# A change to a kernel

A Trainium2 kernel in raw Bass. Each change is traced through the code before it is run; then its result is given, and at the end why.

## The inputs

From the reference program:

~~~python
kernel_name = 'mk_gnn_preln_d2_gnn_r16_6fbc54'
~~~

The reference program's inputs, by name, type and shape:

~~~text
x: float32 [6250, 64]
src: int32 [200000]
dst: int32 [200000]
edge_attr_16: float32 [200000, 16]
L0_gnn_Wl1: float32 [64, 64]
L0_gnn_Wr1: float32 [64, 64]
L0_gnn_a1: float32 [4, 16]
L0_gnn_b1: float32 [64]
L0_gnn_Wl2: float32 [64, 64]
L0_gnn_Wr2: float32 [64, 64]
L0_gnn_a2: float32 [4, 16]
L0_gnn_b2: float32 [64]
L0_gnn_Wl3: float32 [64, 64]
L0_gnn_Wr3: float32 [64, 64]
L0_gnn_a3: float32 [4, 16]
L0_gnn_b3: float32 [64]
L1_gnn_W_edge: float32 [64, 16]
L1_gnn_b_edge: float32 [64]
L1_gnn_W1: float32 [64, 64]
L1_gnn_b1: float32 [64]
L1_gnn_gamma: float32 [64]
L1_gnn_beta: float32 [64]
L1_gnn_W2: float32 [64, 64]
L1_gnn_b2: float32 [64]
~~~

## The kernel

This version passes the check below. Parts that the changes do not touch are left out, as marked.

~~~python
from contextlib import ExitStack
import numpy as np
import concourse.bass as bass
from concourse import mybir
ALU = mybir.AluOpType
ACT = mybir.ActivationFunctionType
# ... lines 7 to 12 stand in the diff
N, C, H, O = 6250, 64, 4, 16
E, KE = 200000, 16
LAYERS = 3
G = 16
# ... lines 17 to 32 stand in the diff
HALF = HO // 2 + 1
V = H * HO
TW = C + H
WW = TW + C
ROW = V + H
# ... lines 38 to 44 left out
def build(nc, t):
    with ExitStack() as ctx:
        def sb(name, shape, dt=F32):
            return ctx.enter_context(nc.sbuf_tensor("sb_" + name, shape, dt))
        def sem(name):
            return ctx.enter_context(nc.semaphore(name))
        def two(name):
            return [sem(f"{name}{k}") for k in range(2)]
        xl_table = nc.dram_tensor("xl_table", (NB, TW), F32, kind="Internal").ap()
        xr_table = nc.dram_tensor("xr_table", (NB, C), F32, kind="Internal").ap()
        marks = nc.dram_tensor("marks", (EP + NB, C), F32, kind="Internal").ap()
        state_rows = nc.dram_tensor("state_rows", (EP + 1 + P, ROW), F32, kind="Internal").ap()
        agg_rows = nc.dram_tensor("agg_rows", (EP + 1 + P, C), F32, kind="Internal").ap()
# ... lines 58 to 72 stand in the diff
        ranks_i = sb("ranks_i", [P, 2, B], I32)
# ... lines 74 to 80 stand in the diff
        dst_before_i = wide[:, B * SR + J:B * SR + 2 * J].bitcast(I32)
# ... lines 82 to 102 stand in the diff
        w_gat = sb("w_gat", [C, LAYERS, WW])
        wa = sb("wa", [C, LAYERS, C])
# ... lines 105 to 137 left out
        xl = sb("xl", [P, 2, G, TW])
# ... lines 139 to 143 left out
        lr = sb("lr", [P, G, C])
        e_in = sb("e_in", [P, 2, H, G1])
# ... lines 146 to 156 stand in the diff
        v_heads = v_turn[:, 0:C, :].rearrange("p (o h) g -> p g h o", h=H)
        v_denom = v_turn[:, C:V, :]
        v_lin = v_in[:, 0:C, :]
        lin_run = s_run[:, 0:C, :]
        zT = wide[0:C, 0:NB]
        uT = wide[0:C, NB:2 * NB]
        pG = ctx.enter_context(nc.psum_tensor("pG", [P, 4, 512], F32))
        pT, pP = pG[:, 0:2, :], pG[:, 2:4, :]
        pB = ctx.enter_context(nc.psum_tensor("pB", [P, 2048], F32))
        xr = pB[:, 0:C * G].rearrange("p (c g) -> p c g", g=G)
        at = C * G
        f_flat = pB[:, at:at + HALF * H * G1]
        f_half = f_flat.rearrange("p (o h g) -> p o h g", h=H, g=G1)
        at += HALF * H * G1
        w_turn = pB[:, at:at + H * G].rearrange("p (h g) -> p h g", h=H)
        a_turn = pB[:, at + H * G:at + H * G + C]
        pE = pB[:, 0:1024]
        same_half = pB[:, C * G:C * G + C // 2 * G1]
# ... lines 175 to 178 left out
        s_zero, s_filled, s_wblk0 = sem("zeros_ready"), sem("tables_zeroed"), sem("w_blk_zeroed")
# ... lines 180 to 189 left out
        s_hT, s_hTc, s_pp, s_xlxr = sem("h_turned"), sem("hT_copied"), sem("xlxr_product"), sem("xlxr_copied")
        s_tab_l, s_tab_r = sem("xl_table_out"), sem("xr_table_out")
# ... lines 192 to 198 stand in the diff
        s_idx, s_mark, s_xl = two("idx_in"), two("mark_in"), two("xl_gathered")
        s_passed = sem("waits_passed")
# ... lines 201 to 208 stand in the diff
        s_rarg, s_rexp, s_rsc, s_rback = sem("run_args"), sem("run_exps"), sem("run_scans"), sem("run_carries_back")
# ... lines 210 to 222 left out
        def chain(eng, signal, base=0):
            count = [0]
            def done(ins):
                count[0] += 1
                ins.then_inc(signal, 1)
            def last():
                eng.wait_ge(signal, base + count[0])
            return done, last, count
        K_TURN, K_ENDS, K_NODE = 5, 11, 4 * GROUPS
        block = ctx.enter_context(nc.Block())
        @block.sync
        def _(sp):
# ... lines 235 to 269 left out
            for k in range(2):
                sp.dma_start(code[k], codes[k, :].partition_broadcast(P)).then_inc(s_code[k], 16)
# ... lines 272 to 278 stand in the diff
                             marks_runs[:, bass.ds(turn * (G * C), G * C)]).then_inc(s_mark[k], 16)
            def load_attr(turn, k):
                sp.dma_start(attr[:, k, :], t["attr_t"][bass.ds(turn, 1)].rearrange("a p q -> (a p) q")).then_inc(s_attr[k], 16)
# ... lines 282 to 288 stand in the diff
                    sp.wait_ge(s_xr, turn_all + 1)
# ... lines 290 to 317 stand in the diff
                    load_code(2 * i + (4 + k), k)
# ... lines 319 to 326 stand in the diff
                    for k in range(2):
                        attention_loads(l * TURNS + 2 * i + k, l * PAIRS + i, 2 * i + (2 + k), k, False, False)
# ... lines 329 to 340 stand in the diff
                    sp.wait_ge(s_pg[1], 2 * i + (LAYERS * TURNS + k + 1))
                    load_hot(2 * i + (2 + k), k)
# ... lines 343 to 345 left out
            for g in range(GROUPS):
                sl = slice(g * GB, (g + 1) * GB)
# ... lines 348 to 351 left out
        def _(pool):
# ... lines 353 to 364 left out
            def turn_gathers(use, k, blocks):
                pool.wait_ge(s_used[k], use)
                pool.wait_ge(s_idx[k], (use + 1) * 16)
                pool.sem_inc(s_passed, 1)
                for j in blocks:
                    gather(xl[:, k, j, :], xl_table, idx[:, k, j:j + 1]).then_inc(s_xl[k], 16)
            with pool.Fori(0, LAYERS) as l:
# ... lines 372 to 388 left out
                pool.sem_inc(s_passed, 1)
# ... lines 390 to 402 stand in the diff
            pool.wait_ge(s_mend, LAYERS + 1)
# ... lines 404 to 413 left out
        def _(pe):
# ... lines 415 to 420 left out
            def pe_gather(copied, q, k):
                pe.wait_ge(s_rows[q], copied)
# ... lines 423 to 432 stand in the diff
                    pe.wait_ge(s_h, l * GROUPS + (g + 1))
                    pe.wait_ge(s_hTc, l * GROUPS + g)
                    pe.sem_inc(s_passed, 1)
                    for i in range(GB):
                        product = pe.transpose(place(pT, i)[0:C, :], h[:, g * GB + i, :], ident[:, :])
# ... lines 438 to 441 left out
                    for i in range(GB):
                        product = pe.matmul(product_place(i), hT[:, i, :], w_gat[:, bass.ds(l, 1), :].rearrange("c a w -> c (a w)"),
                                            start=True, stop=True)
                    product.then_inc(s_pp, 1)
                pe.wait_ge(s_parts, (l + 1) * GROUPS)
# ... lines 447 to 458 stand in the diff
                pe.transpose(pT[0:V, 0, 0:P], fin_s[:, :], ident[:, :])
                pe.transpose(pT[0:V, 0, P:2 * P], fin_m[:].rearrange("p o h -> p (o h)"), ident[:, :]).then_inc(s_finT, 1)
# ... lines 461 to 469 left out
            pe.sem_inc(s_passed, 1)
            with pe.Fori(0, PAIRS) as i:
                for k in range(2):
# ... lines 473 to 480 stand in the diff
                    for q in range(2):
                        product = pe.matmul(pE[:, q * 512:(q + 1) * 512], attr[:, k, q * P:(q + 1) * P], w_blk[:, :],
# ... lines 483 to 502 left out
            for g in range(GROUPS):
# ... lines 504 to 506 left out
                for i in range(GB):
                    b = g * GB + i
                    product = pe.matmul(pT[:, i // 4, (i % 4) * P:(i % 4) * P + C], zT[:, b * P:(b + 1) * P], w2t[:, :],
                                        start=True, stop=True)
                product.then_inc(s_o, 1)
        @block.scalar
        def _(act):
# ... lines 514 to 520 stand in the diff
                act.dma_start(table[ZERO_ROW + 1:ZERO_ROW + 1 + P, :], zeros[:, 0:width]).then_inc(s_filled, 16)
            with act.Fori(0, J * C // (B * C)) as i:
                act.dma_start(marks_runs[:, bass.ds(i * (B * C), B * C)], zeros[:, 0:B * C]).then_inc(s_filled, 16)
            act.wait_ge(s_std, 1)
            act.activation(stat[:, 2, :], stat[:, 1, :], ACT.Sqrt).then_inc(s_std, 1)
            def rows_copied(selected, used, q, k):
                act.wait_ge(s_sel[q], selected)
                act.wait_ge(s_used[k], used)
                lo, hi = SHARES[q]
                copy(xl[:, k, GD + lo:GD + hi, :], pG[:, lo:hi, 0:TW]).then_inc(s_rows[q], 1)
            def turn_masks(turn, k):
                copy(pick_turn[:, k], pick[:, :, bass.ds(turn * GE, GE)]).then_inc(s_mask, 1)
            def spread_same(scanned, turn):
                act.wait_ge(s_xr, scanned)
                copy(same_c[:, :, 1:G], same[:, bass.ds(turn, 1), 2:G1].to_broadcast([P, C, G - 1])).then_inc(s_same, 1)
            def spread_neg(turn):
                copy(neg_h[:, :, :], neg[:, bass.ds(turn, 1), :].to_broadcast([P, H, G1])).then_inc(s_e_carried, 1)
# ... lines 538 to 586 stand in the diff
                    copy(hT[:, 4:GB, :], pT[0:C, 1, 0:3 * P].rearrange("p (i q) -> p i q", i=3)).then_inc(s_hTc, 1)
                    act.wait_ge(s_pp, l * GROUPS + (g + 1))
                    for lo, both in ((0, pG[:, 2, 0:3 * WW]), (3, pG[:, 3, 0:3 * WW]), (6, pB[:, 0:WW])):
                        both = both.rearrange("p (i q) -> p i q", q=WW)
                        n = both.shape[1]
                        copy(XL[:, g * GB + lo:g * GB + lo + n, :], both[:, :, 0:TW])
                        ins = copy(XR[:, g * GB + lo:g * GB + lo + n, :], both[:, :, TW:WW])
                    ins.then_inc(s_xlxr, 1)
                act.wait_ge(s_masks, 1)
                act.wait_ge(s_start, l + 1)
                spread_same(l * TURNS, 0)
# ... lines 598 to 619 stand in the diff
                use = i + LAYERS * PAIRS
                turn = 2 * i + k
                turn_all = 2 * i + (k + LAYERS * TURNS)
                act.wait_ge(s_sel[0], turn_all)
# ... lines 624 to 645 stand in the diff
                copy(zT[:, (g * GB + 4) * P:(g + 1) * GB * P], pT[0:C, 1, 0:3 * P]).then_inc(s_zTc, 1)
                act.wait_ge(s_u, g + 1)
                for half, (lo, n) in enumerate(((0, 4), (4, 3))):
                    ins = act.activation(uT[:, (g * GB + lo) * P:(g * GB + lo + n) * P], pP[0:C, half, 0:n * P],
# ... lines 650 to 662 left out
        def _(dve):
            tt, ts, cp, red = dve.tensor_tensor, dve.tensor_scalar, dve.tensor_copy, dve.tensor_reduce
            def over(ap, n):
                return ap.unsqueeze(len(ap.shape)).to_broadcast(list(ap.shape) + [n])
# ... lines 667 to 669 left out
            def layernorm(dst, src, std_before, done, last):
# ... lines 671 to 676 left out
                ts(stat[:, 1, :], stat[:, 1, :], 1.0 / C, EPS, ALU.mult, ALU.add).then_inc(s_std, 1)
                dve.wait_ge(s_std, std_before + 2)
# ... lines 679 to 685 stand in the diff
            dve.memset(same[:, :, 0:1], 0.0)
# ... lines 687 to 770 left out
            done(tt(ranks_f[:, 3, :], ranks_f[:, 3, :], ranks_f[:, 1, :], ALU.subtract)); last()
            done(tt(ranks_f[:, 3, :], ranks_f[:, 3, :], ranks_f[:, 2, :], ALU.mult)); last()
            tt(first_edge[:, :], ranks_f[:, 1, :], ranks_f[:, 3, :], ALU.add).then_inc(s_index, 1)
# ... lines 774 to 785 stand in the diff
                dve.sem_inc(s_passed, 1)
                dve.wait_ge(s_pg[q], gathered)
                dve.sem_inc(s_passed, 1)
                lo, hi = SHARES[q]
                mask = [pick_turn[:, k, stage, lo:hi] for stage in range(3)]
                rows = pG[:, lo:hi, :]
                dve.copy_predicated(rows[:, :, 0:3 * TW], over(mask[0], 3 * TW), rows[:, :, 4 * TW:7 * TW]).then_inc(s_pick, 1)
                dve.wait_ge(s_pick, selects * 2 + 1)
                dve.sem_inc(s_passed, 1)
                dve.copy_predicated(rows[:, :, 0:2 * TW], over(mask[1], 2 * TW), rows[:, :, 2 * TW:4 * TW]).then_inc(s_pick, 1)
                dve.wait_ge(s_pick, selects * 2 + 2)
# ... lines 797 to 810 stand in the diff
                    dve.wait_ge(s_xr_carried, carried)
                dve.scalar_tensor_tensor(out=xr[:, :, 0], in0=xr_carry[:, :], scalar=same[:, turn, 1:2].rearrange("p a b -> p (a b)"), in1=mark[:, k, 0, :],
                                         op0=ALU.mult, op1=ALU.add).then_inc(s_xr_begun, 1)
                dve.wait_ge(s_xr_begun, turn_all + 1)
# ... lines 815 to 874 stand in the diff
                dve.wait_ge(s_xr_first, (l + 1) * 16)
                cp(xr_carry[:, :], xr_first[:, :]).then_inc(s_start, 1)
# ... lines 877 to 891 stand in the diff
            def run_ends(l):
                done, last, steps = chain(dve, s_ends, l * K_ENDS)
                done(cp(fin_s[:, :], s_run[:, :, G]))
# ... lines 895 to 939 left out
            done, last, steps = chain(dve, s_pro, prologue_steps)
            done(tt(x[:], x[:], h[:], ALU.add)); last()
            layernorm(h[:], x[:], 2, done, last).then_inc(s_gin, 1)
            dve.wait_ge(s_gin, 1)
# ... lines 944 to 950 stand in the diff
            def linear_turn(i, k, first=False):
                turn = 2 * i + k
# ... lines 953 to 968 stand in the diff
                dve.sem_inc(s_used[k], 1)
                dve.sem_inc(s_ea_used, 1)
            linear_turn(0, 0, first=True)
            linear_turn(0, 1)
            with dve.Fori(1, PAIRS) as i:
                for k in range(2):
# ... lines 975 to 981 stand in the diff
            dve.tensor_tensor_scan(rs[0:C, 1:P + 1], cont[0:C, :], pT[0:C, 0, 0:P], 0.0, ALU.mult, ALU.add).then_inc(s_rsc, 1)
# ... lines 983 to 985 left out
            for g in range(GROUPS):
                sl = slice(g * GB, (g + 1) * GB)
# ... lines 988 to 1021 left out
    src = np.zeros(EP, np.int32)
# ... lines 1023 to 1030 left out
    data = {
        "x_nodes": x_nodes,
        "src_edges": src.reshape(P, J),
        "dst_edges": dst[1:1 + EP].reshape(P, J),
        "dst_before": dst[0:EP].reshape(P, J),
        "dst_next_run": dst[1 + J::J].reshape(P, 1),
# ... lines 1037 to 1055 left out
    data = {k: np.ascontiguousarray(v) for k, v in data.items()}
# ... lines 1057 to 1061 left out
~~~

## The check

Each version is built for the chip and then run in the instruction-level simulator with its race detector on. The run must end, and the outputs must be finite and agree with the reference within bounds. A version can fail by a data race, a semaphore race, a deadlock, NaN or inf, wrong values, a read of memory that it has not written, or a refusal by the build. The simulator fills memory that was never written with NaN and refuses most reads of bytes that still belong to an earlier tile.

## Change 1, to the kernel above

~~~diff
--- before.py
+++ after.py
@@ -7,6 +7,7 @@
 AX = mybir.AxisListType
 F32 = mybir.dt.float32
 BF16 = mybir.dt.bfloat16
+F32R = mybir.dt.float32r
 I16 = mybir.dt.int16
 I32 = mybir.dt.int32
 P = 128
@@ -17,16 +18,17 @@
 J = 1568
 TURNS = J // G
 PAIRS = TURNS // 2
-SHARES = ((0, 2), (2, 3))
+SHARES = ((0, 2), (2, 4))
 GE = SHARES[-1][1]
 GD = G - GE
-GEL = (3, 3)
 EP = P * J
 B = 49
 NB = P * B
 GB = 7
 GROUPS = B // GB
 EC = GE * P
+HOT = GB * EC
+PARTS = 2
 ROUND = 1.5 * 2.0 ** 23
 G1 = G + 1
 HO = O + 1
@@ -58,15 +60,13 @@
         splitters = nc.dram_tensor("splitters", (SROWS,), I32, kind="Internal").ap()
         ranks = nc.dram_tensor("ranks", (1 + NB,), I32, kind="Internal").ap()
         codes = nc.dram_tensor("codes", (TURNS, EC), I16, kind="Internal").ap()
-        hots = nc.dram_tensor("hots", (TURNS, P, GB * EC), BF16, kind="Internal").ap()
+        hots = nc.dram_tensor("hots", (TURNS, P, HOT), F32, kind="Internal").ap()
         marks_runs = marks[0:EP, :].rearrange("(p j) c -> p (j c)", p=P)
         state_runs = state_rows[0:EP, :].rearrange("(p j) c -> p (j c)", p=P)
         agg_runs = agg_rows[0:EP, :].rearrange("(p j) c -> p (j c)", p=P)
         x = sb("x", [P, B, C])
         h = sb("h", [P, B, C])
-        XL = sb("XL", [P, B, TW])
         XR = sb("XR", [P, B, C])
-        node_rows = sb("node_rows", [P, B, ROW])
         recip = sb("recip", [P, B, H])
         stat = sb("stat", [P, 4, B])
         ranks_f = sb("ranks_f", [P, 4, B])
@@ -74,7 +74,16 @@
         search_row = sb("search_row", [P, B], I32)
         last_edge = sb("last_edge", [P, B], I32)
         first_edge = sb("first_edge", [P, B], I32)
-        wide = sb("wide", [P, 2 * NB + 256])
+        with ExitStack() as early:
+            hot_f = [early.enter_context(nc.sbuf_tensor(f"sb_hot_f{k}", [P, HOT], F32)) for k in range(2)]
+            wide = early.enter_context(nc.sbuf_tensor("sb_wide", [P, 2 * NB + 256], F32))
+        hot = [sb(f"hot{k}", [P, GB, EC], F32R) for k in range(2)]
+        hot_raw = [hot[k][:].rearrange("p m e -> p (m e)").bitcast(F32) for k in range(2)]
+        xl_parts = sb("xl_parts", [P, PARTS, B * TW], F32R)
+        xl_part = [xl_parts[:, k, :] for k in range(PARTS)]
+        sb("wide_rest", [P, 2 * NB + 256 - PARTS * B * TW])
+        node_rows = hot_f[0][:, 0:B * ROW].rearrange("p (b r) -> p b r", b=B)
+        XL = hot_f[1][:, 0:B * TW].rearrange("p (b r) -> p b r", b=B)
         searched = wide[:, 0:B * SR].rearrange("p (b r) -> p b r", b=B)
         searched_i = searched.bitcast(I32)
         dst_i = wide[:, B * SR:B * SR + J].bitcast(I32)
@@ -82,21 +91,19 @@
         split_s = sb("split_s", [P, SROWS // P], I32)
         split_all = XR[:].rearrange("p b c -> p (b c)")[:, 0:SROWS].bitcast(I32)
         split_hit = XR[:].rearrange("p b c -> p (b c)")[:, SROWS:2 * SROWS]
-        part_words = B * TW // 2
-        xl_part = [wide[:, k * part_words:(k + 1) * part_words].bitcast(BF16) for k in range(3)]
-        at = 3 * part_words
-        one_hot = [wide[:, at + k * GB * EC // 2:at + (k + 1) * GB * EC // 2].bitcast(BF16).rearrange("p (m e) -> p m e", m=GB)
-                   for k in range(2)]
-        at += GB * EC
+        at = PARTS * B * TW
+        staged = [wide[:, at + k * HOT // 2:at + (k + 1) * HOT // 2].bitcast(BF16).rearrange("p (m e) -> p m e", m=GB)
+                  for k in range(2)]
+        at += HOT
         code = [wide[:, at + k * EC // 2:at + (k + 1) * EC // 2].bitcast(I16) for k in range(2)]
         at += EC
-        left = wide[:, at:at + 2 * GB * TW].rearrange("p (a n) -> p a n", a=2)
-        at += 2 * GB * TW
+        left = wide[:, at:at + GB * TW]
+        at += GB * TW
         attr = wide[:, at:at + 4 * P].rearrange("p (k e) -> p k e", k=2)
+        assert at + 4 * P <= 2 * NB + 256
         ident = sb("ident", [P, P])
         node_no = sb("node_no", [P, B])
         code_no = sb("code_no", [P, GB])
-        src_r = sb("src_r", [P, 3, TURNS * GE])
         pick = sb("pick", [P, 3, TURNS * GE])
         pick_turn = sb("pick_turn", [P, 2, 3, GE], I32)
         run_no = sb("run_no", [P, 2])
@@ -146,11 +153,13 @@
         m_run = sb("m_run", [P, 2, H, G1])
         wf_arg = sb("wf_arg", [P, 2, H, G])
         v_in = sb("v_in", [P, V, G1])
+        v_g = sb("v_g", [P, G, C])
         s_run = sb("s_run", [P, V, G1])
         turn_out = sb("turn_out", [P, 2, G, ROW])
         pe_src = s[0:TURNS].rearrange("p g c -> p (g c)")[:, 0:EC].bitcast(I32)
         pe_tmp = s[0:TURNS].rearrange("p g c -> p (g c)")[:, EC:2 * EC]
         pe_code = lr[0:TURNS].rearrange("p g c -> p (g c)")[:, 0:EC // 2].bitcast(I16)
+        src_r = turn_out[:].rearrange("p k g r -> p (k g r)")[:, 0:3 * TURNS * GE].rearrange("p (a n) -> p a n", a=3)
         pe_src_r = lr[:].rearrange("p g c -> p (g c)")[:, EC:EC + TURNS * GE].bitcast(I32)
         src_r_flat = src_r[:, 0, :]
         v_turn = v_in[:, :, 1:G1]
@@ -192,7 +201,8 @@
         s_marked, s_xr_first = sem("marks_scattered"), sem("xr_first_in")
         s_start = sem("runs_started")
         s_src, s_code_cut, s_code_out = sem("pe_sources_in"), sem("codes_cut"), sem("codes_out")
-        s_code, s_hot, s_hot_out, s_hot_in = two("code_in"), two("one_hot_built"), two("one_hot_stored"), two("one_hot_in")
+        s_code, s_hot, s_wide = two("code_in"), two("one_hot_built"), two("one_hot_widened")
+        s_hot_out, s_hot_in = two("one_hot_stored"), two("one_hot_in")
         s_pg, s_sel, s_rows = two("pe_gathered"), two("rows_selected"), two("rows_copied")
         s_parts = sem("xl_parts_ready")
         s_part_steps, s_pick, s_mask = sem("dve_part_steps"), sem("dve_pick_steps"), sem("pick_masks_ready")
@@ -201,8 +211,8 @@
         s_xr_carried, s_xr_begun = sem("xr_carried"), sem("xr_begun")
         s_same, s_xrin, s_xr, s_added = sem("same_spread"), sem("xr_row_turned"), sem("xr_scanned"), sem("s_added")
         s_used = two("xl_used")
-        s_args, s_w, s_f = sem("softmax_args_ready"), sem("w_ready"), sem("f_ready")
-        s_e_carried, s_v_carried = sem("max_carried"), sem("sums_carried")
+        s_args, s_w, s_f, s_v = sem("softmax_args_ready"), sem("w_ready"), sem("f_ready"), sem("sums_inputs_ready")
+        s_e_carried = sem("max_carried")
         s_sums, s_out, s_stored = sem("sums_scanned"), sem("turn_out_ready"), two("turn_stored")
         s_turn = sem("dve_turn_steps")
         s_fin, s_finT = sem("run_ends_ready"), sem("run_ends_turned")
@@ -272,7 +282,6 @@
                 sp.dma_start(idx[:, k, :], t["src_edges"][:, k * G:(k + 1) * G]).then_inc(s_idx[k], 16)
             for k in range(2):
                 sp.wait_ge(s_hot[k], 1)
-                sp.dma_start(hots[k], one_hot[k].rearrange("p m e -> p (m e)")).then_inc(s_hot_out[k], 16)
                 sp.dma_start(code[k], codes[2 + k, :].partition_broadcast(P)).then_inc(s_code[k], 16)
             def load_mark(turn, k):
                 sp.dma_start(mark[:, k].rearrange("p g c -> p (g c)"),
@@ -282,7 +291,7 @@
             def load_idx(turn, k):
                 sp.dma_start(idx[:, k, :], t["src_edges"][:, bass.ds(turn * G, G)]).then_inc(s_idx[k], 16)
             def load_hot(turn, k):
-                sp.dma_start(one_hot[k].rearrange("p m e -> p (m e)"),
+                sp.dma_start(hot_raw[k],
                              hots[bass.ds(turn, 1)].rearrange("a p e -> (a p) e")).then_inc(s_hot_in[k], 16)
             def attention_loads(turn_all, use, ahead, k, fresh, last):
                 if not last:
@@ -290,28 +299,42 @@
                     load_mark(ahead, k)
                 sp.wait_ge(s_xl[k], (use + 1) * (16 * GD))
                 load_idx(ahead, k)
-                if fresh and not last:
-                    sp.wait_ge(s_hot[k], use + 2)
-                    sp.dma_start(hots[bass.ds(ahead, 1)].rearrange("a p e -> (a p) e"),
-                                 one_hot[k].rearrange("p m e -> p (m e)")).then_inc(s_hot_out[k], 16)
-                else:
+                if fresh:
+                    if not last:
+                        sp.wait_ge(s_wide[1], turn_all + 3)
+                        sp.sem_inc(s_passed, 1)
+                        store_hot(ahead, k)
+                elif not last:
                     sp.wait_ge(s_pg[1], turn_all + 1)
+                    sp.sem_inc(s_passed, 1)
                     load_hot(ahead, k)
+            def store_hot(turn, k):
+                sp.dma_start(hots[bass.ds(turn, 1)].rearrange("a p e -> (a p) e"), hot_raw[k]).then_inc(s_hot_out[k], 16)
             def load_code(turn, k):
                 sp.dma_start(code[k], codes[bass.ds(turn, 1), :].rearrange("a e -> (a e)").partition_broadcast(P)
                              ).then_inc(s_code[k], 16)
-            def tables_out(l):
+            def tables_out(l, fresh=False):
                 for g in range(GROUPS):
                     sl = slice(g * GB, (g + 1) * GB)
                     sp.wait_ge(s_xlxr, l * GROUPS + (g + 1))
                     sp.dma_start(xl_table.rearrange("(p b) c -> p b c", p=P)[:, sl, :], XL[:, sl, :]).then_inc(s_tab_l, 16)
                     sp.dma_start(xr_table.rearrange("(p b) c -> p b c", p=P)[:, sl, :], XR[:, sl, :]).then_inc(s_tab_r, 16)
+                if not fresh:
+                    load_hot(0, 0)
+                    sp.wait_ge(s_parts, (l + 1) * GROUPS)
+                    sp.sem_inc(s_passed, 1)
+                    sp.wait_ge(s_tab_l, (l + 1) * (16 * GROUPS))
+                    sp.sem_inc(s_passed, 1)
+                    load_hot(1, 1)
                 sp.wait_ge(s_marked, (l + 1) * (16 * B))
                 sp.sem_inc(s_passed, 1)
                 for k in range(2):
                     sp.dma_start(mark[:, k].rearrange("p g c -> p (g c)"),
                                  marks_runs[:, k * (G * C):(k + 1) * (G * C)]).then_inc(s_mark[k], 16)
-            tables_out(0)
+            tables_out(0, fresh=True)
+            for k in range(2):
+                sp.wait_ge(s_wide[1], k + 1)
+                store_hot(k, k)
             with sp.Fori(0, PAIRS - 2) as i:
                 for k in range(2):
                     attention_loads(2 * i + k, i, 2 * i + (2 + k), k, True, False)
@@ -319,8 +342,9 @@
             for k in range(2):
                 attention_loads(TURNS - 4 + k, PAIRS - 2, TURNS - 2 + k, k, True, False)
             for k in range(2):
+                attention_loads(TURNS - 2 + k, PAIRS - 1, k, k, True, True)
+            for k in range(2):
                 sp.wait_ge(s_hot_out[k], 16 * PAIRS)
-                attention_loads(TURNS - 2 + k, PAIRS - 1, k, k, True, True)
             with sp.Fori(1, LAYERS) as l:
                 tables_out(l)
                 with sp.Fori(0, PAIRS - 1) as i:
@@ -329,12 +353,16 @@
                 for k in range(2):
                     attention_loads(l * TURNS + (TURNS - 2 + k), l * PAIRS + (PAIRS - 1), k, k, False, True)
             sp.wait_ge(s_gin, 2)
-            sp.dma_start(xl_table.rearrange("(p b) c -> p (b c)", p=P), XL[:].rearrange("p b c -> p (b c)")).then_inc(s_tab_l, 16)
+            sp.dma_start(xl_table.rearrange("(p b) c -> p (b c)", p=P), XL.rearrange("p b c -> p (b c)")).then_inc(s_tab_l, 16)
             for k in range(2):
                 sp.dma_start(attr[:, k, :], t["attr_t"][k]).then_inc(s_attr[k], 16)
+            load_hot(0, 0)
+            sp.wait_ge(s_parts, (LAYERS + 1) * GROUPS)
+            sp.wait_ge(s_tab_l, 16 * (LAYERS * GROUPS + 1))
+            load_hot(1, 1)
             with sp.Fori(0, PAIRS - 1) as i:
                 for k in range(2):
-                    sp.wait_ge(s_xl[k], (i + 1) * (16 * (G - GEL[k])) + LAYERS * PAIRS * 16 * GD)
+                    sp.wait_ge(s_xl[k], (i + 1) * (16 * GD) + LAYERS * PAIRS * 16 * GD)
                     load_idx(2 * i + (2 + k), k)
                     sp.wait_ge(s_pg[0], 2 * i + (LAYERS * TURNS + k + 1))
                     sp.sem_inc(s_passed, 1)
@@ -390,13 +418,14 @@
                 scatter(state_rows, mend_row[:, 0:1], mend[:, :]).then_inc(s_mended, 16)
                 pool.wait_ge(s_mended, (l + 1) * 16)
                 pool.sem_inc(s_passed, 1)
+                pool.wait_ge(s_hot_out[0], 16 * PAIRS)
                 for g in range(GROUPS):
                     for b in range(g * GB, (g + 1) * GB):
                         gather(node_rows[:, b, :], state_rows, last_edge[:, b:b + 1]).then_inc(s_nrow[g], 16)
             pool.wait_ge(s_tab_l, 16 * (LAYERS * GROUPS + 1))
             with pool.Fori(0, PAIRS) as i:
                 for k in range(2):
-                    turn_gathers(i + LAYERS * PAIRS, k, [j for j in range(G) if not GD <= j < GD + GEL[k]])
+                    turn_gathers(i + LAYERS * PAIRS, k, range(GD))
             pool.wait_ge(s_stored[0], (LAYERS + 1) * (16 * PAIRS))
             pool.wait_ge(s_stored[1], (LAYERS + 1) * (16 * PAIRS))
             gather(local[:, 0:C], agg_rows, run_row[:, 0:1]).then_inc(s_local, 16)
@@ -423,10 +452,10 @@
                 pe.sem_inc(s_passed, 1)
                 for a in range(*SHARES[q]):
                     for m in range(GB):
-                        for part in range(3):
-                            product = pe.matmul(pG[:, a, 0:GB * TW], one_hot[k][:, m, a * P:(a + 1) * P],
+                        for part in range(PARTS):
+                            product = pe.matmul(pG[:, a, 0:GB * TW], hot[k][:, m, a * P:(a + 1) * P],
                                                 xl_part[part][:, m * GB * TW:(m + 1) * GB * TW],
-                                                start=(m == 0 and part == 0), stop=(m == GB - 1 and part == 2))
+                                                start=(m == 0 and part == 0), stop=(m == GB - 1 and part == PARTS - 1))
                 product.then_inc(s_pg[q], 1)
             def attention_layer(l, first):
                 for g in range(GROUPS):
@@ -447,12 +476,13 @@
                 pe.sem_inc(s_passed, 1)
                 with pe.Fori(0, PAIRS) as i:
                     for k in range(2):
-                        if first:
-                            pe.wait_ge(s_hot[k], i + 1)
-                        else:
+                        if not first:
                             pe.wait_ge(s_hot_in[k], (l * PAIRS + i) * 16 - (PAIRS - 1) * 16)
-                        pe.sem_inc(s_passed, 1)
+                            pe.sem_inc(s_passed, 1)
                         for q in range(len(SHARES)):
+                            if first:
+                                pe.wait_ge(s_wide[q], 2 * i + (k + 1))
+                                pe.sem_inc(s_passed, 1)
                             pe_gather(l * TURNS + 2 * i + k, q, k)
                 pe.wait_ge(s_fin, l + 1)
                 pe.sem_inc(s_passed, 1)
@@ -473,8 +503,7 @@
                     pe.wait_ge(s_hot_in[k], i * 16 + ((LAYERS - 1) * PAIRS + 1) * 16)
                     pe.sem_inc(s_passed, 1)
                     pe_gather(2 * i + (LAYERS * TURNS + k), 0, k)
-                    if GEL[k] > 2:
-                        pe_gather(2 * i + (LAYERS * TURNS + k), 1, k)
+                    pe_gather(2 * i + (LAYERS * TURNS + k), 1, k)
                     pe.wait_ge(s_attr[k], (i + 1) * 16)
                     pe.wait_ge(s_ea_used, 2 * i + k)
                     pe.sem_inc(s_passed, 1)
@@ -514,7 +543,7 @@
             def copy(out, in_):
                 return act.activation(out, in_, ACT.Copy)
             act.wait_ge(s_zero, 1)
-            zeros = node_rows[:].rearrange("p b c -> p (b c)")
+            zeros = node_rows.rearrange("p b c -> p (b c)")
             for table in (state_rows, agg_rows):
                 width = table.shape[1]
                 act.dma_start(table[ZERO_ROW:ZERO_ROW + 1, :], zeros[0:1, 0:width]).then_inc(s_filled, 16)
@@ -538,49 +567,79 @@
             def turn_marks(marked, k):
                 act.wait_ge(s_mark[k], marked)
                 copy(xr[:, :, 1:G], mark[:, k, 1:G, :].rearrange("p g c -> p c g")).then_inc(s_xrin, 1)
-            def hand_out(all_done, stored, turn, k, attention):
+            def widen(built, used, k, stored=None):
+                act.wait_ge(s_hot[k], built)
+                if stored is not None:
+                    act.wait_ge(s_hot_out[k], stored)
+                for q, (lo, hi) in enumerate(SHARES):
+                    act.wait_ge(s_pg[q], used)
+                    act.sem_inc(s_passed, 1)
+                    copy(hot[k][:, :, lo * P:hi * P], staged[k][:, :, lo * P:hi * P]).then_inc(s_wide[q], 1)
+            def hand_out_max(stored, k):
+                act.wait_ge(s_stored[k], stored)
+                copy(turn_out[:, k, :, V:ROW], m_run[:, k, :, 1:G1].rearrange("p h g -> p g h"))
+            def hand_out(all_done, turn, k):
+                act.wait_ge(s_sums, all_done)
+                copy(turn_out[:, k, :, 0:V], s_run[:, :, 1:G1].rearrange("p v g -> p g v")).then_inc(s_out, 1)
+                act.wait_ge(s_out, all_done)
+                act.dma_start(state_runs[:, bass.ds(turn * (G * ROW), G * ROW)],
+                              turn_out[:, k].rearrange("p g r -> p (g r)")).then_inc(s_stored[k], 16)
+            def hand_out_linear(all_done, stored, turn, k):
                 act.wait_ge(s_sums, all_done)
                 act.wait_ge(s_stored[k], stored)
-                rows = turn_out[:, k].rearrange("p g r -> p (g r)")
-                if attention:
-                    copy(turn_out[:, k, :, V:ROW], m_run[:, k, :, 1:G1].rearrange("p h g -> p g h"))
-                    copy(turn_out[:, k, :, 0:V], s_run[:, :, 1:G1].rearrange("p v g -> p g v")).then_inc(s_out, 1)
-                    target = state_runs[:, bass.ds(turn * (G * ROW), G * ROW)]
-                else:
-                    rows = rows[:, 0:G * C]
-                    copy(rows.rearrange("p (g c) -> p g c", g=G), lin_run[:, :, 1:G1].rearrange("p c g -> p g c")).then_inc(s_out, 1)
-                    target = agg_runs[:, bass.ds(turn * (G * C), G * C)]
+                rows = turn_out[:, k].rearrange("p g r -> p (g r)")[:, 0:G * C]
+                copy(rows.rearrange("p (g c) -> p g c", g=G), lin_run[:, :, 1:G1].rearrange("p c g -> p g c")).then_inc(s_out, 1)
                 act.wait_ge(s_out, all_done)
-                act.dma_start(target, rows).then_inc(s_stored[k], 16)
-            def attention_turn(l, i, k, first=False, last=False):
+                act.dma_start(agg_runs[:, bass.ds(turn * (G * C), G * C)], rows).then_inc(s_stored[k], 16)
+            def sums_factors():
+                act.activation(v_denom, wf_arg[:, 0], ACT.Exp)
+                return act.activation(f_half[:, :, :, 1:G1], wf_arg[:, 1].unsqueeze(1).to_broadcast([P, HALF, H, G]), ACT.Exp)
+            def sums_carry():
+                copy(v_in[:, :, 0:1], s_run[:, :, G:G1])
+            def attention_turn(l, i, k, first=False, second=False, last=False, fresh=False):
                 use = l * PAIRS + i
                 turn = 2 * i + k
                 turn_all = l * TURNS + 2 * i + k
-                if not last:
-                    spread_same(turn_all + 1, turn + 1)
-                rows_copied(turn_all + 1, use, 1, k)
                 if not first:
-                    hand_out(turn_all, (use + k - 1) * 16, turn - 1, 1 - k, True)
+                    act.wait_ge(s_sums, l * TURNS + (2 * i + (k - 1)))
+                    act.wait_ge(s_used[1 - k], use + k)
+                    act.wait_ge(s_args, turn_all)
+                    if not second:
+                        hand_out_max((use - 1) * 16, k)
+                        sums_carry()
+                    sums_factors().then_inc(s_f, 1)
+                    copy(v_turn[:, 0:C, :].rearrange("p c g -> p g c"), v_g[:].rearrange("p g (h o) -> p g o h", h=H)).then_inc(s_v, 1)
                 if not last:
                     act.wait_ge(s_added, turn_all + 1)
                     copy(xr_carry[:, :].unsqueeze(2), xr[:, :, G - 1:G]).then_inc(s_xr_carried, 1)
-                if not first:
-                    copy(v_in[:, :, 0:1], s_run[:, :, G:G1]).then_inc(s_v_carried, 1)
-                if not last:
                     act.wait_ge(s_xr_carried, l * (TURNS - 1) + turn + 1)
                     act.sem_inc(s_passed, 1)
                     turn_marks((use + k + 1) * 16, 1 - k)
-                act.wait_ge(s_sums, turn_all)
+                    turn_masks(turn + 1, 1 - k)
+                else:
+                    hand_out(l * TURNS + (2 * i + (k - 1)), turn - 2, k)
+                    act.wait_ge(s_sums, turn_all)
+                    sums_carry()
                 act.wait_ge(s_args, turn_all + 1)
-                act.activation(w_turn, wf_arg[:, 0], ACT.Exp)
-                act.activation(f_half[:, :, :, 1:G1], wf_arg[:, 1].unsqueeze(1).to_broadcast([P, HALF, H, G]), ACT.Exp).then_inc(s_w, 1)
-                act.activation(v_denom, wf_arg[:, 0], ACT.Exp).then_inc(s_f, 1)
-                if not last:
+                act.activation(w_turn, wf_arg[:, 0], ACT.Exp).then_inc(s_w, 1)
+                if last:
+                    sums_factors().then_inc(s_v, 1)
+                    act.wait_ge(s_v, turn_all + 1)
+                    act.sem_inc(s_f, 1)
+                else:
+                    spread_same(turn_all + 1, turn + 1)
+                    rows_copied(turn_all + 2, use + k, 0, 1 - k)
                     copy(e_in[:, 0, :, 0:1], m_run[:, k, :, G:G1])
                     spread_neg(turn + 1)
-                    turn_masks(turn + 1, 1 - k)
-                    rows_copied(turn_all + 2, use + k, 0, 1 - k)
-            def attention_layer(l):
+                if not first and not second and not last:
+                    hand_out(l * TURNS + (2 * i + (k - 1)), turn - 2, k)
+                if not last:
+                    if fresh:
+                        widen(i + 2, turn_all + 1, k, stored=(i + 1) * 16)
+                    rows_copied(turn_all + 2, use + k, 1, 1 - k)
+            def attention_layer(l, fresh):
+                if not fresh:
+                    act.wait_ge(s_hot_out[1], 16 * PAIRS)
                 for g in range(GROUPS):
                     act.wait_ge(s_hT, l * GROUPS + (g + 1))
                     copy(hT[:, 0:4, :], pT[0:C, 0, :].rearrange("p (i q) -> p i q", i=4))
@@ -598,22 +657,33 @@
                 spread_neg(0)
                 turn_masks(0, 0)
                 turn_marks((l * PAIRS + 1) * 16, 0)
-                rows_copied(l * TURNS + 1, l * PAIRS, 0, 0)
-                attention_turn(l, 0, 0, first=True)
-                attention_turn(l, 0, 1)
+                if fresh:
+                    act.wait_ge(s_filled, 16 * (4 + J // B))
+                    widen(1, 0, 0)
+                    act.wait_ge(s_parts, GROUPS)
+                    act.wait_ge(s_tab_l, 16 * GROUPS)
+                    widen(1, 0, 1)
+                for q in range(len(SHARES)):
+                    rows_copied(l * TURNS + 1, l * PAIRS, q, 0)
+                attention_turn(l, 0, 0, first=True, fresh=fresh)
+                attention_turn(l, 0, 1, second=True, fresh=fresh)
                 with act.Fori(1, PAIRS - 1) as i:
                     for k in range(2):
-                        attention_turn(l, i, k)
+                        attention_turn(l, i, k, fresh=fresh)
                 attention_turn(l, PAIRS - 1, 0)
                 attention_turn(l, PAIRS - 1, 1, last=True)
-                hand_out((l + 1) * TURNS, (l + 1) * (16 * PAIRS) - 16, TURNS - 1, 1, True)
+                hand_out_max((l + 1) * (16 * PAIRS) - 16, 0)
+                hand_out((l + 1) * TURNS - 1, TURNS - 2, 0)
+                hand_out_max((l + 1) * (16 * PAIRS) - 16, 1)
+                hand_out((l + 1) * TURNS, TURNS - 1, 1)
                 act.wait_ge(s_rarg, l + 1)
                 act.activation(rf[0:V, :], ra[0:V, 0, :], ACT.Exp)
                 act.activation(rt[0:V, :], ra[0:V, 1, :], ACT.Exp).then_inc(s_rexp, 1)
                 act.wait_ge(s_marg, l + 1)
                 act.activation(mw[:, :, :], mw[:, :, :], ACT.Exp).then_inc(s_mexp, 1)
-            with act.Fori(0, LAYERS) as l:
-                attention_layer(l)
+            attention_layer(0, True)
+            with act.Fori(1, LAYERS) as l:
+                attention_layer(l, False)
             act.wait_ge(s_std, 3)
             act.activation(stat[:, 2, :], stat[:, 1, :], ACT.Sqrt).then_inc(s_std, 1)
             def linear_turn(i, k, first=False):
@@ -624,22 +694,21 @@
                 act.wait_ge(s_sel[1], turn_all)
                 turn_masks(turn, k)
                 rows_copied(turn_all + 1, use, 0, k)
-                if GEL[k] > 2:
-                    rows_copied(turn_all + 1, use, 1, k)
+                rows_copied(turn_all + 1, use, 1, k)
                 act.wait_ge(s_sums, turn_all)
                 copy(same_half.rearrange("p (c g) -> p c g", g=G1), same[:, bass.ds(turn, 1), :].to_broadcast([P, C // 2, G1]))
                 copy(v_lin[:, :, 0:1], lin_run[:, :, G:G1]).then_inc(s_same, 1)
                 act.wait_ge(s_lin, turn + 1)
                 act.activation(v_lin[:, :, 1:G1], s[:].rearrange("p g c -> p c g"), ACT.Relu).then_inc(s_lin_relu, 1)
                 if not first:
-                    hand_out(turn_all, (use + k - 1) * 16, turn - 1, 1 - k, False)
+                    hand_out_linear(turn_all, (use + k - 1) * 16, turn - 1, 1 - k)
             act.wait_ge(s_gin, 4)
             linear_turn(0, 0, first=True)
             linear_turn(0, 1)
             with act.Fori(1, PAIRS) as i:
                 for k in range(2):
                     linear_turn(i, k)
-            hand_out((LAYERS + 1) * TURNS, (LAYERS + 1) * (16 * PAIRS) - 16, TURNS - 1, 1, False)
+            hand_out_linear((LAYERS + 1) * TURNS, (LAYERS + 1) * (16 * PAIRS) - 16, TURNS - 1, 1)
             for g in range(GROUPS):
                 act.wait_ge(s_zT, g + 1)
                 copy(zT[:, g * GB * P:(g * GB + 4) * P], pT[0:C, 0, :])
@@ -679,7 +748,7 @@
                 done(dve.reciprocal(stat[:, 3, :], stat[:, 2, :])); last()
                 return dve.scalar_tensor_tensor(out=dst, in0=centred, scalar=0.0, in1=over(stat[:, 3, :], C),
                                                 op0=ALU.max, op1=ALU.mult)
-            dve.memset(node_rows[:], 0.0).then_inc(s_zero, 1)
+            dve.memset(node_rows, 0.0).then_inc(s_zero, 1)
             dve.memset(w_blk[:], 0.0).then_inc(s_wblk0, 1)
             dve.memset(f_flat, 0.0)
             dve.memset(same_c[:, :, 0:1], 0.0)
@@ -774,12 +843,13 @@
             dve.wait_ge(s_index, 1)
             dve.sem_inc(s_masks, 1)
             flat3 = "p a b -> p (a b)"
-            def build_one_hot(built, k):
+            def build_one_hot(built, k, widened=None):
                 dve.wait_ge(s_code[k], (built + 1) * 16)
-                dve.wait_ge(s_hot_out[k], built * 16)
+                if widened is not None:
+                    dve.wait_ge(s_wide[1], widened)
                 dve.sem_inc(s_passed, 1)
                 for m in range(GB):
-                    ins = ts(one_hot[k][:, m, :], code[k], code_no[:, m:m + 1], None, ALU.is_equal)
+                    ins = ts(staged[k][:, m, :], code[k], code_no[:, m:m + 1], None, ALU.is_equal)
                 ins.then_inc(s_hot[k], 1)
             def select_rows(gathered, masked, selects, k, q):
                 dve.wait_ge(s_mask, masked)
@@ -797,14 +867,12 @@
                 dve.sem_inc(s_passed, 1)
                 dve.copy_predicated(rows[:, :, 0:TW], over(mask[2], TW), rows[:, :, TW:2 * TW]).then_inc(s_sel[q], 1)
             def cut_parts(g, base):
-                done, last, steps = chain(dve, s_part_steps, base + g * 4)
+                done, last, steps = chain(dve, s_part_steps, base + g * 2)
                 src = XL[:, g * GB:(g + 1) * GB, :].rearrange("p b c -> p (b c)")
                 sl = slice(g * GB * TW, (g + 1) * GB * TW)
                 done(cp(xl_part[0][:, sl], src)); last()
-                done(tt(left[:, 0, :], src, xl_part[0][:, sl], ALU.subtract)); last()
-                done(cp(xl_part[1][:, sl], left[:, 0, :])); last()
-                done(tt(left[:, 1, :], left[:, 0, :], xl_part[1][:, sl], ALU.subtract)); last()
-                cp(xl_part[2][:, sl], left[:, 1, :]).then_inc(s_parts, 1)
+                done(tt(left, src, xl_part[0][:, sl].bitcast(F32), ALU.subtract)); last()
+                cp(xl_part[1][:, sl], left).then_inc(s_parts, 1)
             def scan_xr(turn_all, turn, k, carried):
                 dve.wait_ge(s_xrin, turn_all + 1)
                 if carried is not None:
@@ -815,60 +883,66 @@
                 dve.wait_ge(s_same, turn_all + 1)
                 xr_flat = xr.rearrange(flat3)
                 dve.tensor_tensor_scan(xr_flat, same_c[:].rearrange(flat3), xr_flat, 0.0, ALU.mult, ALU.add).then_inc(s_xr, 1)
-            def scan_sums(turn_all, carried, attention=True, used=None, k=0):
-                if attention:
-                    dve.wait_ge(s_used[k], used)
-                    dve.wait_ge(s_f, turn_all + 1)
-                    if carried is not None:
-                        dve.wait_ge(s_v_carried, carried)
-                    factors, cuts = f_flat, ((0, HALF * H), (HALF * H, V))
-                else:
-                    factors, cuts = same_half, ((0, C // 2), (C // 2, C))
+            def scan_sums(turn_all, factors, halves):
                 dve.wait_ge(s_out, turn_all)
-                for lo, hi in cuts:
+                for lo, hi in halves:
                     n = (hi - lo) * G1
                     ins = dve.tensor_tensor_scan(s_run[:, lo:hi, :].rearrange(flat3), factors[:, 0:n],
                                                  v_in[:, lo:hi, :].rearrange(flat3), 0.0, ALU.mult, ALU.add)
                 ins.then_inc(s_sums, 1)
-            def attention_turn(l, i, k, first=False, second=False, last_turn=False, build=False):
+            def attention_sums(turn_all):
+                dve.wait_ge(s_v, turn_all + 1)
+                scan_sums(turn_all, f_flat, ((0, HALF * H), (HALF * H, V)))
+            def linear_sums(turn_all):
+                scan_sums(turn_all, same_half, ((0, C // 2), (C // 2, C)))
+            def attention_turn(l, i, k, first=False, last_turn=False, build=False):
                 use = l * PAIRS + i
                 turn = 2 * i + k
                 turn_all = l * TURNS + 2 * i + k
                 before = l * TURNS + (2 * i + (k - 1))
-                carried = None if second else l * (TURNS - 1) + (2 * i + (k - 1))
                 done, last, steps = chain(dve, s_turn, turn_all * K_TURN)
-                select_rows(turn_all + 1, turn_all + 1, turn_all * 2 + 1, k, 1)
-                if not first:
-                    scan_sums(before, carried, used=use + k, k=1 - k)
-                if build:
-                    build_one_hot(i + 1, k)
                 dve.wait_ge(s_xr, turn_all + 1)
                 for q in range(len(SHARES)):
                     dve.wait_ge(s_rows[q], turn_all + 1)
                 dve.wait_ge(s_xl[k], (use + 1) * (16 * GD))
                 tt(s[:], xl[:, k, :, 0:C], xr.rearrange("p c g -> p g c"), ALU.add).then_inc(s_added, 1)
                 dve.wait_ge(s_added, turn_all + 1)
+                dve.wait_ge(s_f, turn_all)
                 done(dve.scalar_tensor_tensor(out=lr[:], in0=s[:], scalar=0.0, in1=blocks(a_turn, G), op0=ALU.max, op1=ALU.mult)); last()
                 e_turn = e_in[:, 0, :, 1:G1]
                 done(red(e_turn.rearrange("p h g -> p g h"), lr[:].rearrange("p g (h o) -> p g h o", h=H), AX.X, ALU.add)); last()
+                if last_turn:
+                    attention_sums(before)
                 done(tt(e_turn, e_turn, xl[:, k, :, C:TW].rearrange("p g h -> p h g"), ALU.add)); last()
                 dve.wait_ge(s_e_carried, turn_all + 1)
                 done(dve.tensor_tensor_scan(m_run[:, k].rearrange(flat3), neg_h[:].rearrange(flat3), e_in[:, 0].rearrange(flat3),
                                             0.0, ALU.add, ALU.max)); last()
                 done(tt(e_in[:, 1, :, 1:G1], m_run[:, k, :, 0:G], neg_h[:, :, 1:G1], ALU.add)); last()
                 tt(wf_arg[:], e_in[:, :, :, 1:G1], blocks(m_run[:, k, :, 1:G1], 2), ALU.subtract).then_inc(s_args, 1)
-                if not last_turn:
+                xl_heads = xl[:, k, :, 0:C].rearrange("p g (h o) -> p g h o", h=H)
+                weights = over(w_turn.rearrange("p h g -> p g h"), O)
+                if last_turn:
+                    dve.wait_ge(s_v, turn_all + 1)
+                    dve.wait_ge(s_sums, turn_all)
+                    tt(v_heads, xl_heads, weights, ALU.mult).then_inc(s_used[k], 1)
+                    dve.wait_ge(s_used[k], use + 1)
+                    attention_sums(turn_all)
+                else:
+                    select_rows(turn_all + 2, turn_all + 2, turn_all * 2 + 2, 1 - k, 0)
+                    dve.wait_ge(s_w, turn_all + 1)
+                    dve.wait_ge(s_v, turn_all)
+                    tt(v_g[:].rearrange("p g (h o) -> p g h o", h=H), xl_heads, weights, ALU.mult).then_inc(s_used[k], 1)
+                    if build:
+                        build_one_hot(i + 1, k, turn_all + 1)
                     scan_xr(turn_all + 1, bass.ds(turn + 1, 1), 1 - k, l * (TURNS - 1) + turn + 1)
-                    select_rows(turn_all + 2, turn_all + 2, turn_all * 2 + 2, 1 - k, 0)
-                dve.wait_ge(s_w, turn_all + 1)
-                dve.wait_ge(s_sums, turn_all)
-                tt(v_heads, xl[:, k, :, 0:C].rearrange("p g (h o) -> p g h o", h=H), over(w_turn.rearrange("p h g -> p g h"), O),
-                   ALU.mult).then_inc(s_used[k], 1)
+                    select_rows(turn_all + 2, turn_all + 2, turn_all * 2 + 3, 1 - k, 1)
+                    if not first:
+                        attention_sums(before)
                 assert steps[0] == K_TURN, steps[0]
             def attention_layer(l, build):
                 for g in range(GROUPS):
                     dve.wait_ge(s_xlxr, l * GROUPS + (g + 1))
-                    cut_parts(g, l * (4 * GROUPS))
+                    cut_parts(g, l * (2 * GROUPS))
                 ts(a_turn, a_all[:, bass.ds(l * C, C)], 1.0 - SLOPE, None, ALU.mult)
                 dve.memset(e_in[:, 0, :, 0:1], NEG)
                 dve.memset(v_in[:, :, 0:1], 0.0)
@@ -877,15 +951,15 @@
                 dve.wait_ge(s_start, l + 1)
                 dve.sem_inc(s_passed, 1)
                 scan_xr(l * TURNS, slice(0, 1), 0, None)
-                select_rows(l * TURNS + 1, l * TURNS + 1, l * (2 * TURNS), 0, 0)
+                for q in range(len(SHARES)):
+                    select_rows(l * TURNS + 1, l * TURNS + 1, l * (2 * TURNS) + q, 0, q)
                 attention_turn(l, 0, 0, first=True, build=build)
-                attention_turn(l, 0, 1, second=True, build=build)
+                attention_turn(l, 0, 1, build=build)
                 with dve.Fori(1, PAIRS - 1) as i:
                     for k in range(2):
                         attention_turn(l, i, k, build=build)
                 attention_turn(l, PAIRS - 1, 0)
                 attention_turn(l, PAIRS - 1, 1, last_turn=True)
-                scan_sums(l * TURNS + (TURNS - 1), (l + 1) * (TURNS - 1), used=(l + 1) * PAIRS, k=1)
                 dve.wait_ge(s_sums, (l + 1) * TURNS)
                 dve.sem_inc(s_passed, 1)
                 run_ends(l)
@@ -944,7 +1018,7 @@
             tt(XL[:, :, 0:C], h[:], blocks(be_all[:, :], B), ALU.add).then_inc(s_gin, 1)
             dve.wait_ge(s_gin, 2)
             for g in range(GROUPS):
-                cut_parts(g, LAYERS * 4 * GROUPS)
+                cut_parts(g, LAYERS * 2 * GROUPS)
             tt(x[:], x[:], blocks(b2_all[:, :], B), ALU.add).then_inc(s_gin, 1)
             dve.memset(s_run[:], 0.0).then_inc(s_gin, 1)
             dve.wait_ge(s_gin, 4)
@@ -953,16 +1027,14 @@
                 turn_all = 2 * i + (k + LAYERS * TURNS)
                 selects = 4 * i + (2 * k + 2 * LAYERS * TURNS)
                 select_rows(turn_all + 1, turn_all + 1, selects, k, 0)
-                if GEL[k] > 2:
-                    select_rows(turn_all + 1, turn_all + 1, selects + 1, k, 1)
+                select_rows(turn_all + 1, turn_all + 1, selects + 1, k, 1)
                 if not first:
                     dve.wait_ge(s_lin_relu, turn)
                     dve.wait_ge(s_same, turn_all)
-                    scan_sums(2 * i + (LAYERS * TURNS + k - 1), None, attention=False)
+                    linear_sums(2 * i + (LAYERS * TURNS + k - 1))
                 dve.wait_ge(s_rows[0], turn_all + 1)
-                if GEL[k] > 2:
-                    dve.wait_ge(s_rows[1], turn_all + 1)
-                dve.wait_ge(s_xl[k], (i + 1) * (16 * (G - GEL[k])) + LAYERS * PAIRS * 16 * GD)
+                dve.wait_ge(s_rows[1], turn_all + 1)
+                dve.wait_ge(s_xl[k], (i + 1) * (16 * GD) + LAYERS * PAIRS * 16 * GD)
                 dve.wait_ge(s_ea[k], i + 1)
                 tt(s[:], xl[:, k, :, 0:C], pE.rearrange("p (g c) -> p g c", g=G), ALU.add).then_inc(s_lin, 1)
                 dve.wait_ge(s_lin, turn + 1)
@@ -975,7 +1047,7 @@
                     linear_turn(i, k)
             dve.wait_ge(s_lin_relu, TURNS)
             dve.wait_ge(s_same, (LAYERS + 1) * TURNS)
-            scan_sums((LAYERS + 1) * TURNS - 1, None, attention=False)
+            linear_sums((LAYERS + 1) * TURNS - 1)
             dve.wait_ge(s_sums, (LAYERS + 1) * TURNS)
             cp(fin_s[:, 0:C], lin_run[:, :, G]).then_inc(s_fin, 1)
             dve.wait_ge(s_finT, LAYERS + 1)
~~~

### Trace

1. Hunks in order.
- Constants: F32R added; SHARES ((0,2),(2,4)), so GE=4, GD=12, EC=512, HOT=3584; PARTS=2.
- Buffers: `hots` becomes F32. `hot_f`, `wide` are opened and closed early, then `hot`, `xl_parts` and `wide_rest` are allocated. `node_rows`, `XL` and `src_r` become views, and `v_g` is new.
- Semaphores: `s_wide` and `s_v` are added, `s_v_carried` is dropped.
- sync: stores and loads of `hot_raw`, with a moved preload.
- gpsimd: `s_hot_out[0]` wait; linear gathers over GD.
- tensor: two F32R parts; per-share `s_wide` wait.
- scalar: `widen`, a split `hand_out`, a reordered turn.
- vector: `staged`, shorter `cut_parts`, later sums and a reordered turn.

2. Layout. Early: 2×3584 + 12800 words. Afterwards: 2×3584 + 2·49·68 (6664) + 6136 (`wide_rest`), the same sum. `node_rows` needs 49·72 = 3528 and `XL` 3332, both within 3584. In `wide`: parts to 6664, `staged` to 10248, `code` to 10760, `left` to 11236, `attr` to 11748, below 12800. `pe_src`/`pe_tmp` fill 1024 words exactly; `pe_src_r` ends at 904; `src_r` takes 1176 of 2304. The SBUF total cannot be formed; the net growth is about 3 KB.

3. Do the moved `code` bytes meet early users of `wide`? `searched` and `dst_i` extents depend on SR, and the waits before the first code load are left out. The printed lines show no fault there.

4. Operands. `hot` and `xl_part` are both F32R; each matmul streams 476 columns, within a 512-word bank. ScalarE writes `hot` from bf16, and VectorE writes both parts. The subtraction uses `.bitcast(F32)`. DMA uses the F32 view on both sides, so no cast occurs on the sync queue. One-hot values are 0 and 1; two parts carry a value and its remainder. Whether the builder demands more of a bitcast DMA write is not stated.

5. Layer 0 `hot`. `widen(1,0,0)` and `widen(1,0,1)` take `s_wide` to 2; turn t then widens t+2, taking it to t+3. The fresh turns are 0 to TURNS-3, so the last is TURNS-1. PE waits `2 * i + (k + 1)`: 1 at t=0, 98 at t=97. Overwrite of `hot[k]` waits `s_pg[q]` ≥ t+1 and `s_hot_out[k]` ≥ (i+1)·16. At i=0,k=0 that store is `store_hot(0, 0)`, which needs `s_wide[1]` ≥ 1 only, already met. No cycle.

6. `staged` and `code`. Build i+1 waits `s_wide[1]` ≥ t+1, the widening of the slot's previous contents. sync reloads `code[k]` after `s_wide[1]` ≥ t+3, which followed ScalarE's `s_hot[k]` ≥ i+2. The removed direct wait is therefore covered.

7. Could `hot[0]` hit `node_rows`? The zero DMAs number 4 + 1568/49 = 36, matching `16 * (4 + J // B)` before the first widen. The gather into `node_rows` waits for `s_hot_out[0]` ≥ 16·PAIRS and comes after scans that needed every PE gather. `load_hot(0, 0)` follows all `s_xlxr` of the layer, and those follow h. For `hot[1]` and `XL`, widen waits `s_parts` and `s_tab_l`; later layers load after the same two. ScalarE's next XL writes follow `s_hot_out[1]` and the PE products. In the linear part, columns C:TW of XL hold one-hot leftovers, finite and unused by `s`.

8. `s_hot_in`: layer 1, i=0 waits 16, met by the preload; each layer adds PAIRS loads per slot; layer 2 waits (PAIRS+1)·16; linear i=0 waits (2·PAIRS+1)·16. Each is met.

9. Delayed sums. `s_f` and `s_v` gain one in turns 1 to 97 and one more in the last turn, so T per layer. In turn t VectorE waits `s_f` ≥ t before it touches `lr`, so ScalarE's `hand_out_max` of turn t-2 and its reads of `wf_arg` t-1 are finished. `v_g` is rewritten after `s_v` ≥ t, when t-1 has been copied. ScalarE writes `v_in` and `f_half` after `s_sums` ≥ t-1, so sums t-2 have been read.

10. `s_out`: turn t hands out t-2, giving t-1; sums of t-1 wait exactly that. Turn 1 needs 0, turn 2 needs 1. Last turn: sums T-2 needs T-2, supplied by handing out T-3; sums T-1 needs T-1, supplied after the turn by `hand_out((l + 1) * TURNS - 1, TURNS - 2, 0)`, whose `s_sums` wait is already met. `s_stored[k]` ≥ (use-1)·16 before each slot reuse also fits, and turns 0 and 1 skip it.

11. Could layer l+1 turn 0 overwrite `m_run[:,0]` before the final max copy, since `act.sem_inc(s_f, 1)` fires earlier? That turn waits `s_rows`, which ScalarE increments only after the previous layer's hand-outs. Ordered.

12. PSUM banks. In pB, `a_turn`, `w_turn` and the end of `f_flat` share bank 3. VectorE's `a_turn` read follows `s_f`; the `w_turn` write follows `s_args`; the next factors follow `s_used[1 - k]` and `s_sums`. The last turn waits `s_v` before reading `w_turn`. The Trainium skill's PSUM page says two engines on one bank and quadrant collide even on reads; these waits keep them apart. In pG, share 0 uses banks 0-1 and share 1 banks 2-3, so ScalarE's copy of share 0 beside VectorE's select of share 1 does not meet.

13. Progress in turn 0: ScalarE masks after `s_added`; VectorE selects q0 and makes `v_g`; build waits `s_wide[1]` ≥ 1; scan takes `same_c`; q1 select waits PE turn 1, fed by `s_rows` = 1 and `s_wide` = 2. ScalarE's widen needs `s_hot` = 2, built by then. Selects number 2t+2 and 2t+3, matching `s_pick` steps; linear counts continue at 2·LAYERS·TURNS. The chain count in `cut_parts` is 2 per group, matching its base.

14. Forecast. No counted wait fails. The riskiest new access is the F32R reuse of bytes shared by `XL` and `hot[1]`, closed by `act.wait_ge(s_tab_l, 16 * GROUPS)` with `s_parts`, and later by `s_hot_out[1]`. What remains is the unformed space total, the builder's view of F32R, and the unseen early users of `wide`. A pass is expected.

Verdict before the run: it passes the check (chance of passing: 72 in 100).

### Result

The version read memory that it had not written, or went out of bounds.

~~~text
RuntimeError: Attempt to read data for sbuf tensor sb_hot_f1 (id: 17) accessed memory that's potentially conflicting with
  - sb_hot1 (line 50, 
~~~

## Trying a fix

The message, cut after "line 50,", refuses a read through `sb_hot_f1`, the tensor of `XL`, of bytes that belong to `sb_hot1`; line 50 is the `return` in `sb`. Each attention layer rewrites all 68 columns of `XL`, but before the linear part `tt(XL[:, :, 0:C], ...)` writes only 64. By then `load_hot` has filled `hot[1]` over the same bytes, so columns `C:TW` are one-hot words. The `xl_table` store and `cut_parts` read whole rows. The fault was set off by making `XL` a view of `hot_f[1]`; step 7 saw the leftovers and let them pass as finite. A repair can write those 4 columns through `XL` before `s_gin` reaches 2, which covers both readers. `node_rows` is gathered whole in the attention layers, and in the linear part it is gathered and read in columns `0:C` alone, so it needs nothing.

~~~diff
--- before.py
+++ after.py
@@ -1016,4 +1016,5 @@
             layernorm(h[:], x[:], 2, done, last).then_inc(s_gin, 1)
             dve.wait_ge(s_gin, 1)
+            dve.memset(XL[:, :, C:TW], 0.0)
             tt(XL[:, :, 0:C], h[:], blocks(be_all[:, :], B), ALU.add).then_inc(s_gin, 1)
             dve.wait_ge(s_gin, 2)
~~~

The memset precedes the add on VectorE, so the add's increment of `s_gin` to 2 covers both writes, and every byte of `XL` belongs to `sb_hot_f1` when the store and the cuts read it. No count or space changes. The memset is ordered after the last use of `hot[1]` just as the add is, and the linear turns never use the zeroed columns. What remains is a second fault in the linear part or the tail, in left-out lines. Chance of passing: 84 in 100.

The patched version passed the check.

The pass confirms that the four unwritten columns were the fault and that no second one hid behind it in the check; the patched version was not run on a chip. The patch removes the refused read by writing the bytes under the name `XL`. No value that `s` uses changes, so the kernel's outputs are the same with and without it, and for a chip it only quiets the check. It adds one VectorE memset and gives up no wait and no part of the change. A whole-`XL` memset, with a wait before the add, would also serve.

## Why change 1 failed

The rule that decides the case is the check's own: most reads, these two among them, are refused while their bytes still belong to another tensor. It comes from the stated check, and it asks who wrote the bytes last, not whether the values are finite.

Before change 1 `XL` was its own tensor, so columns `C:TW` still held layer 2's values when the linear stage read whole rows.

By the code, a chip would not be harmed. The leftovers are one-hot 0 or 1, matmul columns do not mix, and the linear turn's add reads `xl[:, k, :, 0:C]`.

The trace in hindsight. Step 7 reached the exact bytes. It closed the suspicion on the values and their use, while the check asks under which name the bytes were last written.

The printed code showed this before the run. A list of the last writer per column of `XL` would have given `load_hot` for `C:TW`, beside two readers that take every column.

Step 14 repeated the error. It named the bytes shared by `XL` and `hot[1]` as the riskiest access and closed them with waits (`s_tab_l`, `s_parts`, `s_hot_out[1]`). Those order the reuse but rewrite nothing; the patched version passes with the same waits and one more write. The trace named no second fault, and the recounted growth of about 3 KB in step 2 holds.

To carry over. When a tensor becomes a view of bytes that another tensor reuses, check at each stage that every column a reader takes was rewritten under that name since the last reuse. Harmless leftover values do not satisfy a checker that tracks ownership.
